# A change to a kernel

A Trainium2 kernel in raw Bass. Each change is traced through the code before it is run; then its result is given, and at the end why.

## The inputs

From the reference program:

~~~python
kernel_name = 'mk_xattn_ffn_d1_seqx_r8_1e18ba'
~~~

The reference program's inputs, by name, type and shape:

~~~text
x: float32 [4, 512, 128]
ctx_768: float32 [4, 77, 96]
L0_xattn_Wq: float32 [128, 128]
L0_xattn_bq: float32 [128]
L0_xattn_Wkv: float32 [256, 96]
L0_xattn_bkv: float32 [256]
L0_xattn_Wo: float32 [128, 128]
L0_xattn_bo: float32 [128]
L0_ffn_gate_w: float32 [8, 128]
L0_ffn_wg: float32 [8, 512, 128]
L0_ffn_wu: float32 [8, 512, 128]
L0_ffn_wd: float32 [8, 128, 512]
~~~

## The kernel

This version passes the check below. Parts that the changes do not touch are left out, as marked.

~~~python
from contextlib import ExitStack
import concourse.bass as bass
from concourse import mybir
ALU = mybir.AluOpType
ACT = mybir.ActivationFunctionType
F32 = mybir.dt.float32
F32R = mybir.dt.float32r
BF16 = mybir.dt.bfloat16
U32 = mybir.dt.uint32
X = mybir.AxisListType.X
P = 128
B, L, D = 4, 512, 128
LT = L // P
NT = B * LT
M, C = 77, 96
H, DH = 16, 8
G = 4
QD = H // G
E, I, TOPK = 8, 512, 2
IC = I // P
EPS = 1e-5
SCALE = float(DH) ** -0.5
ROW_HI, ROW_LO, ROW_KLO, ROW_MAX = 0, 8, 16, 24
SPAN = B * L + P
TILES = B * L * TOPK // P + E - 1
DUMMY = TILES - B * L * TOPK // P
ROWW = D + 2
RET = B * L * TOPK
LAST = TILES - 1
BEFORE = 5
STAGED = 4
WARM = 24
FILL = {"T": 6, "Y": 16}
PHASE_AT = (0, 8, 16, TILES)
PHASE_BATCHES = (2, 3, 4)
for _n in range(2):
    assert (PHASE_BATCHES[_n] * L * TOPK - E * (P - 1)) // P >= PHASE_AT[_n + 1]
PHASE_MAX = max(b - a for a, b in zip(PHASE_AT, PHASE_AT[1:]))
EULER = 2.718281828459045
YR = 4
def xattn_moe(nc, x, ctxT, wq, bq, stack, wk, wv, wo, bo, gateT, wgu, wd, low, out):
    xg = nc.dram_tensor("xg", (E * SPAN + DUMMY * P, ROWW), F32, kind="Internal").ap()
    yr = nc.dram_tensor("yr", (RET + P, D), F32, kind="Internal").ap()
    with ExitStack() as ctx:
        def sb(name, shape, dt=F32):
            return ctx.enter_context(nc.sbuf_tensor(name, shape, dt))
        def sem(name):
            return ctx.enter_context(nc.semaphore(name))
        xb = sb("xb", [P, B, LT, D])
        ctxT_s = sb("ctxT_s", [C + 1, B * M])
        wq_s = sb("wq_s", [D, D])
        bq_s = sb("bq_s", [P, 1])
        stack_s = sb("stack_s", [P, 2, QD, P], F32R)
        wk_s = sb("wk_s", [C + 1, QD, P])
        wv_s = sb("wv_s", [C + 1, D])
        wo_s = sb("wo_s", [D, D])
        bo_s = sb("bo_s", [P, D])
        gateT_s = sb("gateT_s", [D, E])
# ... lines 59 to 62 left out
        KS, KS_AT = QD * (B - 1) * G * M, E * 2 * 2 * I - QD * (B - 1) * G * M
        wd_s = sb("wd_s", [P, E, IC * D])
        ident = sb("ident", [P, P])
        before = sb("before", [P, P], BF16)
# ... lines 67 to 71 left out
        lane = sb("lane", [P, E])
        ret_row = sb("ret_row", [P, NT, TOPK])
        stat = sb("stat", [P, LT, 6])
        mv1 = sb("mv1", [P, B, LT, 2])
# ... lines 76 to 81 left out
        Q_AT = 4
# ... lines 83 to 86 left out
        def keys(b):
            return ks[:, :, b] if b < B - 1 else ks_last[:]
        vp = sb("vp", [M, B, 2, 2, G, 32])
        nmx = sb("nmx", [P, 2, LT, G, QD])
        nmp = sb("nmp", [P, 2, LT, 2, G * QD], F32R)
        nmT = sb("nmT", [2 * H, 2, L], F32R)
        ER = 4
        ex = sb("ex", [M, ER, 2, L])
        osb = sb("osb", [P, 2, L])
        stack_in = osb[:].rearrange("p a (i r) -> p a i r", r=P)
        rd = sb("rd", [P, 2, LT, 2 * G])
        an = sb("an", [P, LT, 2, 2 * G, DH])
        anT = sb("anT", [D, L])
        x2_even = sb("x2_even", [P, 2, LT, D])
        x2 = [x2_even[:, 0], xb[:, 1], x2_even[:, 1], xb[:, 3]]
        stat2 = sb("stat2", [P, LT, 6])
        mv2 = sb("mv2", [P, LT, 2])
        ve2 = sb("ve2", [P, LT])
        rstd2 = sb("rstd2", [P, LT])
        xs = sb("xs", [P, NT, TOPK, ROWW])
        xn = xs[:, :, 0, 0:D].rearrange("p (b t) d -> p b t d", b=B)
        yb = xs[:].rearrange("p t k w -> p (t k w)")[:, 0:NT * TOPK * D].rearrange("p (t k d) -> p t k d", k=TOPK, d=D)
        x2T = sb("x2T", [D, L])
        lg = sb("lg", [P, LT, E])
        top = sb("top", [P, LT, 8])
        topi = sb("topi", [P, LT, 8], U32)
        topf = sb("topf", [P, LT, TOPK])
        pick = sb("pick", [P, TOPK, LT, E])
        chosen = sb("chosen", [P, LT, E], BF16)
        gap = sb("gap", [P, LT])
        gexp = sb("gexp", [P, LT])
        gden = sb("gden", [P, LT])
        head = sb("head", [P, E])
        pos = sb("pos", [P, LT, E])
        posk = sb("posk", [P, TOPK, LT, E])
        rowf = sb("rowf", [P, TOPK, LT])
        row = sb("row", [P, NT, TOPK], U32)
        base = sb("base", [P, E])
        steps128 = sb("steps128", [1, NT])
        tile_no = sb("tile_no", [1, TILES])
        count = sb("count", [1, E])
        more = sb("more", [1, E, NT])
        ntile = sb("ntile", [1, E])
        used = sb("used", [1, E + 1])
# ... lines 131 to 139 left out
        blkf = sb("blkf", [1, PHASE_MAX])
        tile_expert = sb("tile_expert", [1, TILES], U32)
        tile_block = sb("tile_block", [1, TILES], U32)
        pad_at = sb("pad_at", [1, E], U32)
        padrow = sb("padrow", [P, ROWW])
        warm = sb("warm", [P, 1])
        xt = xb[:, 0].rearrange("p t d -> p (t d)")[:, 0:2 * ROWW].rearrange("p (n w) -> p n w", n=2)
        ysb = xb[:, 2, 0:YR]
        ehi, elo = qs[1][:, 0, 0:2 * P].rearrange("p (n m) -> p n m", n=2), qs[1][:, 1, 0:2 * P].rearrange("p (n m) -> p n m", n=2)
        meta = sb("meta", [P, TILES, 2])
        sg, hid, hT = qt, osb, xnT
        ridx = sb("ridx", [P, YR], U32)
        work = [ctx.enter_context(nc.psum_tensor(f"work{n}", [P, 512], F32)) for n in range(3)]
        opv = ctx.enter_context(nc.psum_tensor("opv", [P, 512], F32))
        st = ctx.enter_context(nc.psum_tensor("st", [P, G, 512], F32))
        s_x = [sem(f"s_xin{b}") for b in range(B)]
        s_wk = sem("s_wk"); s_wq = sem("s_wq"); s_wvo = sem("s_wvo"); s_wgu = [sem(f"s_wgu{e}") for e in range(E)]; s_wd = sem("s_wd")
        s_id = sem("s_id"); s_cst = sem("s_cst"); s_pool = sem("s_pool")
        s_dve = sem("s_dve")
        s_stat1 = sem("s_stat1"); s_rstd1 = sem("s_rstd1"); s_xn = sem("s_xn"); s_xb = sem("s_xb")
        s_kps = sem("s_kps"); s_kr = sem("s_kr"); s_ksr = sem("s_ksr"); s_kz = sem("s_kz")
        s_ks = sem("s_ks"); s_ks2 = sem("s_ks2")
        s_vps = sem("s_vps"); s_vp = sem("s_vp")
        s_xT = sem("s_xT"); s_xnT = sem("s_xnT")
        s_stack = sem("s_stack"); s_sel = sem("s_sel"); s_lowg = sem("s_lowg"); s_low = sem("s_low"); s_pq = sem("s_pq"); s_qlo = sem("s_qlo"); s_q = sem("s_q"); s_qt = sem("s_qt"); s_qs = sem("s_qs")
        s_l = sem("s_l"); s_mx = sem("s_mx"); s_nt = sem("s_nt"); s_nmp = sem("s_nmp"); s_nm = sem("s_nm")
        s_nmd = [sem(f"s_nmd{n}") for n in range(2)]
        s_s = sem("s_s"); s_e = sem("s_e"); s_pv = sem("s_pv"); s_osb = sem("s_osb")
        s_ot = sem("s_ot"); s_an = sem("s_an"); s_at = sem("s_at"); s_anT = sem("s_anT")
        s_wo = sem("s_wo"); s_x2 = sem("s_x2"); s_stat2 = sem("s_stat2"); s_rstd2 = sem("s_rstd2")
        s_xs = sem("s_xs"); s_x2t = sem("s_x2t"); s_x2T = sem("s_x2T")
        s_g = sem("s_g"); s_lg = sem("s_lg"); s_gap = sem("s_gap"); s_gexp = sem("s_gexp"); s_prob = sem("s_prob")
        s_chosen = sem("s_chosen"); s_rk = sem("s_rk"); s_pos = sem("s_pos"); s_row = sem("s_row")
        s_disp = [sem(f"s_disp{b}") for b in range(B)]; s_out = sem("s_out")
        s_warm = sem("s_warm"); s_pad = sem("s_pad"); s_padw = sem("s_padw"); s_tab = sem("s_tab")
        s_ld = [sem(f"s_ld{n}") for n in range(2)]
        s_meta = sem("s_meta")
        s_t = sem("s_t"); s_eT = sem("s_eT"); s_elo = sem("s_elo"); s_whi = sem("s_whi"); s_wlo = sem("s_wlo"); s_wlo2 = sem("s_wlo2"); s_gate = sem("s_gate"); s_up = sem("s_up")
        s_silu = sem("s_silu"); s_hid = sem("s_hid"); s_h = sem("s_h"); s_hT = sem("s_hT")
        s_d = sem("s_d"); s_y = sem("s_y")
        s_ret = [sem(f"s_ret{n}") for n in range(YR)]
        s_ks3 = sem("s_ks3"); s_end = sem("s_end"); s_second = sem("s_second");
        s_yb = [sem(f"s_yb{n}") for n in range(B)]
        s_fin = sem("s_fin")
        PAIRS, EARLY = H // 2, 3
        split_at = dict(zip((3, 6, 7, 9, 25, 26, 27, 28), range(E)))
        ON_POOL = Q_AT
        def to_scores(b):
            rest = ([("Q", b, i) for i in range(QD)] +
                    [("R", b, lt, i) for lt in range(LT) for i in range(QD)] + [("T", b)])
            at = 12 if b else 21
            return rest[:at] + [("X", b + 1), ("P", b + 1)] * (b + 1 < B) + rest[at:]
        def from_values(b):
            return [[("O", b, 0)], [("O", b, 1)], [("A", b)], [("W", b)], [], [("N2", b), ("Y", b)],
                    [("G", b), ("G2", b), ("G3", b)], [("K", b)]]
        steps = [("M", 0), ("KP", 0), ("N", 0), ("KP", 1), ("KP", 2), ("KP", 3), ("X", 0), ("KB", 0), ("P", 0), ("KB", 1), ("KB", 2), ("KB", 3)]
        first = to_scores(0)
        steps += first[:1] + [("M", 1)] + first[1:4] + [("N", 1)] + first[4:] + [("VP", 0)]
        queue = []
        for n in range(B * PAIRS + 1):
# ... lines 200 to 202 left out
            if n == 0 or (n + EARLY) % PAIRS == 0:
                nxt = (n + EARLY) // PAIRS + 1
                if nxt < B:
                    queue += to_scores(nxt)
            ahead = 4 if j in (2, 4, 6) else 3
            steps += [s for s in queue[:ahead] if s[0] != "T"]
            if n and n % 2 == 0:
# ... lines 210 to 225 left out
        for c, piece in enumerate(([("O", last, 1)], [("A", last)], [("W", last)], [("N2", last)], [("Y", last)], [("G", last), ("G2", last)],
                                   [("G3", last), ("K", last)], [("TB", 2)])):
            steps += [("L", c)] + piece
        steps += [("L", c) for c in range(8, PHASE_AT[2] + 2)]
        tail = {("O", last, 1), ("A", last), ("W", last), ("Y", last), ("G", last), ("K", last)}
        reader = {"X": (s_xnT, lambda b: b + 1), "P": (s_qt, lambda b: b + 1), "Q": (s_qs, lambda b, i: QD * b + i + 1),
                  "R": (s_mx, lambda b, lt, i: NT * b + QD * lt + i + 1), "T": (s_nm, lambda b: b + 1),
                  "O": (s_an, lambda b, h: 2 * b + h + 1), "A": (s_anT, lambda b: b + 1),
                  "W": (s_x2, lambda b: b + 1), "Y": (s_x2T, lambda b: b + 1),
                  "G": (s_lg, lambda b: b + 1), "K": (s_pos, lambda b: b + 1)}
        uses = [s for s in steps if s[0] in reader]
        bank, earlier, held = {}, {}, [None, None, None]
        for n, s in enumerate(uses):
            bank[s] = 2 if s in tail else n % 3
            earlier[s] = held[bank[s]]
            held[bank[s]] = s
        def read_out(eng, s):
            if s:
                who, value = reader[s[0]]
                eng.wait_ge(who, value(*s[1:]))
        free = [[s for s in uses if bank[s] == n][-1] for n in range(2)]
        def claim(eng, s):
            read_out(eng, earlier[s])
            return work[bank[s]]
        FIRST, STOP, UNROLL = PHASE_AT[2] + 2, LAST, 4
        assert (STOP - FIRST) % UNROLL == 0 and UNROLL % YR == 0
        def pipeline(eng, step):
            with eng.Fori(0, (STOP - FIRST) // UNROLL) as i:
                for c in range(UNROLL):
                    step(UNROLL * i + FIRST + c, FIRST + c)
            for t in range(STOP, LAST + 3):
                step(t, t)
        def at_least(eng, s, value):
            if not isinstance(value, int) or value > 0:
                eng.wait_ge(s, value)
        block = ctx.enter_context(nc.Block())
        @block.sync
        def _(sp):
            def load_x(b):
                sp.dma_start(xb[:, b], x[b].rearrange("(t p) d -> p t d", p=P)).then_inc(s_x[b], 16)
            def load_wgu(e):
                sp.dma_start(wgu_s[:, e % STAGED, :], wgu[e]).then_inc(s_wgu[e], 16)
            load_x(0)
            for dst, src in ((ctxT_s[0:C], ctxT[0:C]), (wk_s[0:C], wk[0:C])):
                sp.dma_start(dst, src).then_inc(s_wk, 16)
            for b in range(1, B):
                load_x(b)
            for e in range(STAGED):
                load_wgu(e)
            for b in range(B):
                sp.wait_ge(s_nm, b + 1)
                for n in range(2):
                    sp.dma_start(qs[b % 2][ROW_MAX + n:P:32, :, :].bitcast(F32),
                                 nmT[H * n:H * n + H, b % 2, :].bitcast(F32)).then_inc(s_nmd[b % 2], 16)
                if b == 0:
                    for e in range(E):
                        sp.dma_start(wd_s[:, e, :], wd[e]).then_inc(s_wd, 16)
                    sp.wait_ge(s_pad, 1)
                    sp.dma_start(xg[E * SPAN:E * SPAN + P * DUMMY, :].rearrange("(n p) w -> p n w", p=P),
                                 padrow[:, None, :].to_broadcast([P, DUMMY, ROWW])).then_inc(s_padw, 16)
                if b == 1:
                    for e in range(STAGED, E):
                        sp.wait_ge(s_wlo, e - STAGED + 1)
                        load_wgu(e)
            blocks = xg.rearrange("(n p) w -> n p w", p=P)
            def load(t, c):
                blk = sp.value_load(tile_block[0:1, bass.ds(t, 1)], min_val=0, max_val=E * SPAN // P + DUMMY - 1)
                at_least(sp, s_t, t - 1)
                at_least(sp, s_meta, t - 1)
                sp.dma_start(xt[:, c % 2, :],
                             blocks[bass.ds(blk, 1)].rearrange("a p w -> (a p) w")).then_inc(s_ld[c % 2], 16)
            def pads():
                sp.wait_ge(s_end, 1)
                for e in range(E):
                    at = sp.value_load(pad_at[0:1, e:e + 1], min_val=e * SPAN, max_val=e * SPAN + B * L)
                    sp.dma_start(xg[bass.ds(at, P), :], padrow[:]).then_inc(s_padw, 16)
            for t in range(FIRST):
                if t == PHASE_AT[0]:
                    sp.wait_ge(s_tab, 1)
                    sp.wait_ge(s_x2, 1)
                    for b in range(PHASE_BATCHES[0]):
                        sp.wait_ge(s_disp[b], 16 * LT * TOPK)
                elif t == PHASE_AT[1]:
                    sp.wait_ge(s_tab, 2)
                    sp.wait_ge(s_disp[2], 16 * LT * TOPK)
                elif t == PHASE_AT[2] - 5:
                    pads()
                elif t == PHASE_AT[2]:
                    sp.wait_ge(s_tab, 3)
                    sp.wait_ge(s_disp[3], 16 * LT * TOPK)
                    sp.wait_ge(s_padw, 16 * (E + 1))
                load(t, t)
            with sp.Fori(FIRST // 2, (TILES - 1) // 2) as i:
                for c in range(2):
                    load(2 * i + c, FIRST + c)
            load(LAST, LAST)
            for n in range(YR):
                sp.wait_ge(s_ret[n], 16 * ((TILES + YR - 1 - n) // YR))
            for b in range(B):
                sp.dma_start(yb[:, LT * b:LT * b + LT].rearrange("p t k d -> p t (k d)"),
                             yr[TOPK * L * b:TOPK * L * (b + 1), :].rearrange("(t p k) d -> p t (k d)", p=P, k=TOPK)).then_inc(s_yb[b], 16)
            for b in range(B):
                sp.wait_ge(s_fin, 2 * b + 2)
                sp.dma_start(out[b].rearrange("(t p) d -> p t d", p=P), x2[b]).then_inc(s_out, 16)
            sp.wait_ge(s_out, 16 * B)
        @block.gpsimd
        def _(pool):
            pool.memset(ident[:], 0.0).then_inc(s_pool, 1)
            pool.memset(before[:], 1.0).then_inc(s_pool, 1)
            pool.wait_ge(s_pool, 1)
            pool.affine_select(out=ident[:], in_=ident[:], compare_op=ALU.not_equal, fill=1.0, base=0,
                               pattern=[[-1, P]], channel_multiplier=1).then_inc(s_id, 1)
            pool.memset(negpow[:], -0.5).then_inc(s_pool, 1)
            pool.memset(low_rows[:], -1.0).then_inc(s_pool, 1)
            pool.memset(stack_in, 0.0).then_inc(s_pool, 1)
            pool.wait_ge(s_pool, 4)
            pool.affine_select(out=low_rows[:], in_=low_rows[:], compare_op=ALU.is_ge, fill=0.0, base=-ROW_KLO,
                               pattern=[[-32, G]], channel_multiplier=1).then_inc(s_lowg, 1)
            pool.wait_ge(s_lowg, 1)
            pool.affine_select(out=low_rows[:], in_=low_rows[:], compare_op=ALU.is_ge, fill=0.0, base=ROW_KLO + DH - 1,
                               pattern=[[32, G]], channel_multiplier=-1).then_inc(s_lowg, 1)
            pool.wait_ge(s_pool, 5)
            for first in (ROW_HI, ROW_LO, ROW_KLO):
                rows = stack_in[:, int(first == ROW_LO)].rearrange("p i (g r) -> p i g r", g=G)[:, :, :, first:first + DH]
                pool.affine_select(out=rows, in_=rows, compare_op=ALU.not_equal, fill=1.0, base=0,
                                   pattern=[[-G * DH, QD], [-DH, G], [-1, DH]], channel_multiplier=1).then_inc(s_sel, 1)
            pool.memset(vp[:], 0.0).then_inc(s_pool, 1)
            done = 6
            def rstd_1(b):
                pool.wait_ge(s_stat1, b + 1)
                pool.tensor_tensor(rstd1[:, b], ve1[:, b], negpow[:], ALU.pow).then_inc(s_rstd1, 1)
            rstd_1(0)
            pool.wait_ge(s_pool, done)
            for j in range(2):
                pool.memset(vp[:, :, :, j, :, 16 * j + DH:16 * j + DH + 1], 1.0).then_inc(s_cst, 1)
            pool.affine_select(out=before[:], in_=before[:], compare_op=ALU.is_gt, fill=0.0, base=0,
                               pattern=[[1, P]], channel_multiplier=-1).then_inc(s_cst, 1)
            pool.memset(ones[:], 1.0).then_inc(s_cst, 1)
            pool.iota(lane[:], [[1, E]], base=0, channel_multiplier=0,
                      allow_small_or_imprecise_dtypes=True).then_inc(s_cst, 1)
            pool.iota(head[:], [[SPAN, E]], base=0, channel_multiplier=0,
                      allow_small_or_imprecise_dtypes=True).then_inc(s_cst, 1)
            pool.iota(ret_row[:], [[TOPK * P, NT], [1, TOPK]], base=0, channel_multiplier=TOPK,
                      allow_small_or_imprecise_dtypes=True).then_inc(s_cst, 1)
            rstd_1(1)
            pool.memset(padrow[:], 0.0).then_inc(s_pool, 1)
            done += 1
            pool.wait_ge(s_pool, done)
            pool.iota(padrow[:, D + 1:D + 2], [[0, 1]], base=RET, channel_multiplier=1,
                      allow_small_or_imprecise_dtypes=True).then_inc(s_pad, 1)
            pool.iota(base[:], [[SPAN, E]], base=0, channel_multiplier=0,
                      allow_small_or_imprecise_dtypes=True).then_inc(s_cst, 1)
            pool.iota(steps128[:], [[P, NT]], base=0, channel_multiplier=0,
                      allow_small_or_imprecise_dtypes=True).then_inc(s_cst, 1)
            pool.iota(tile_no[:], [[1, TILES]], base=0, channel_multiplier=0,
                      allow_small_or_imprecise_dtypes=True).then_inc(s_cst, 1)
            pool.memset(one8[:], 1.0).then_inc(s_cst, 1)
            pool.memset(euler[:], EULER).then_inc(s_pool, 1)
            pool.memset(used[:], 0.0).then_inc(s_cst, 1)
            pool.memset(taken[:], 0.0).then_inc(s_cst, 1)
            pool.memset(ks_last[:].bitcast(F32), 0.0).then_inc(s_pool, 1)
            done += 2
            pool.wait_ge(s_pool, done)
            pool.wait_ge(s_ksr, QD)
# ... lines 390 to 394 left out
            for b in range(B):
                if b >= 2:
                    rstd_1(b)
                pool.wait_ge(s_xn, b + 1)
                pool.tensor_tensor(xb[:, b], xb[:, b], bo_s[:, None, :].to_broadcast([P, LT, D]), ALU.add).then_inc(s_xb, 1)
                for e in ((), (), (0,), range(1, ON_POOL))[b]:
                    pool.wait_ge(s_whi, e + 1)
                    pool.tensor_tensor(wlo[:, e], wgu_s[:, e], whi[:, e].bitcast(F32), ALU.subtract).then_inc(s_wlo, 1)
            def rstd_2(b):
                pool.wait_ge(s_stat2, b + 1)
                if b:
                    pool.wait_ge(s_xs, b)
                pool.tensor_tensor(rstd2[:], ve2[:], negpow[:], ALU.pow).then_inc(s_rstd2, 1)
            def dispatch(b, n):
                t, k = LT * b + n // TOPK, n % TOPK
                pool.indirect_dma_start(out=xg, out_offset=bass.IndirectOffsetOnAxis(ap=row[:, t, k:k + 1], axis=0),
                                        in_=xs[:, t, k, :], in_offset=None).then_inc(s_disp[b], 16)
            def second(b):
                tb = slice(LT * b, LT * b + LT)
                pool.wait_ge(s_xs, b + 1)
                pool.tensor_copy(xs[:, tb, 1, 0:D], xs[:, tb, 0, 0:D]).then_inc(s_second, 1)
            def rows_ready(b):
                pool.wait_ge(s_second, b + 1)
                pool.wait_ge(s_prob, b + 1)
                pool.wait_ge(s_row, b + 1)
            last_row = pool.to_reg(RET - 1)
            def step(t, c):
                if c >= 2:
                    slot = (c - 2) % YR
                    pool.wait_ge(s_y, t - 1)
                    pool.nop(nofuse=True)
                    pool.indirect_dma_start(out=yr, out_offset=bass.IndirectOffsetOnAxis(ap=ridx[:, slot:slot + 1], axis=0),
                                            in_=ysb[:, slot, :], in_offset=None,
                                            bounds_check=last_row, oob_is_err=False).then_inc(s_ret[slot], 16)
            for b in range(B - 1):
                if b == 0:
                    rstd_2(b)
                second(b)
                rows_ready(b)
                for n in range(LT * TOPK):
                    if (b, n) in ((0, LT * TOPK - 1), (1, LT * TOPK - 2)):
                        rstd_2(b + 1)
                    if b == B - 2 and n == LT * TOPK - 1:
                        step(2, 2)
                    dispatch(b, n)
            b = B - 1
            rstd_2(b)
            step(3, 3)
            second(b)
# ... lines 444 to 449 left out
            between = {2: 7, 4: 8, 6: 9}
            for n in range(LT * TOPK):
                dispatch(b, n)
                if n in between:
# ... lines 454 to 458 left out
        def _(pe):
            pe.wait_ge(s_id, 1)
            def fill(count, to=st[:, 3]):
                for n in range(count):
                    nc.tensor.transpose(to[:, 0:P], ident[:], ident[:])
            down_expert = [pe.alloc_register(f"down_expert{n}") for n in range(2)]
            expert = {}
            def step(t, c):
                if c == -1:
                    read_out(pe, free[0])
                elif c == 0:
                    pe.wait_ge(s_e, PAIRS * B)
                    pe.wait_ge(s_wd, 16 * E)
                    pe.wait_ge(s_wlo, ON_POOL)
                    pe.wait_ge(s_wlo2, E - ON_POOL)
                elif c == 1:
                    pe.wait_ge(s_osb, 2 * B)
                elif c == 2:
                    read_out(pe, free[1])
                if c in PHASE_AT[:-1]:
                    pe.wait_ge(s_tab, PHASE_AT.index(c) + 1)
                if 0 <= c <= LAST:
                    e = pe.value_load(tile_expert[0:1, bass.ds(t, 1)], min_val=0, max_val=E - 1)
                    expert[c] = e
                    pe.wait_ge(s_elo, t + 1)
                    for n, done in ((0, s_gate), (1, s_up)):
                        whi_e, wlo_e = (w[:, bass.ds(e, 1), I * n:I * n + I].rearrange("p a n -> p (a n)") for w in (whi, wlo))
                        nc.tensor.matmul(st[:, 2 * n + c % 2, :], ehi[:, c % 2, :], whi_e, start=True, stop=False)
                        nc.tensor.matmul(st[:, 2 * n + c % 2, :], ehi[:, c % 2, :], wlo_e, start=False, stop=False)
                        nc.tensor.matmul(st[:, 2 * n + c % 2, :], elo[:, c % 2, :], whi_e, start=False, stop=True).then_inc(done, 1)
                if c + 1 <= LAST:
                    pe.wait_ge(s_ld[(c + 1) % 2], 8 * (t + 1 - (c + 1) % 2) + 16)
                    nc.tensor.transpose(work[0][:, 0:P], xt[:, (c + 1) % 2, 0:D], ident[:]).then_inc(s_t, 1)
                if 1 <= c <= LAST + 1:
                    pe.wait_ge(s_hid, t)
                    at_least(pe, s_hT, t - 1)
                    for n in range(IC):
                        last = nc.tensor.transpose(opv[:, P * n:P * n + P], hid[:, (c + 1) % 2, P * n:P * n + P], ident[:])
                    last.then_inc(s_h, 1)
                if c >= 2:
                    if isinstance(t, int) and STOP <= c < STOP + 2:
                        down_e = pe.value_load(tile_expert[0:1, t - 2:t - 1], min_val=0, max_val=E - 1)
                    elif not isinstance(t, int) and c < FIRST + 2:
                        down_e = bass.RuntimeValue.of_register_unchecked(down_expert[c % 2], min_val=0, max_val=E - 1)
                    else:
                        down_e = expert[c - 2]
                    pe.wait_ge(s_hT, t - 1)
                    at_least(pe, s_y, t - 2)
                    for n in range(IC):
                        last = nc.tensor.matmul(work[1][:, 0:D], hT[:, c % 2, P * n:P * n + P],
                                                wd_s[:, bass.ds(down_e, 1), D * n:D * n + D].rearrange("p a n -> p (a n)"),
                                                start=(n == 0), stop=(n == IC - 1))
                    last.then_inc(s_d, 1)
                if c in (FIRST - 2, FIRST - 1, FIRST + UNROLL - 2, FIRST + UNROLL - 1):
                    pe.reg_mov(down_expert[c % 2], e)
            fill(WARM)
            for s in steps:
# ... lines 516 to 521 left out
                elif kind == "KP":
                    i = s[1]
                    pe.wait_ge(s_wk, 16 * 4)
                    nc.tensor.matmul(st[:, i, 0:B * M], wk_s[:, i, :], ctxT_s[:], start=True, stop=True).then_inc(s_kps, 1)
                elif kind == "VP":
                    pe.wait_ge(s_wvo, 16 * 5)
# ... lines 528 to 535 left out
                elif kind == "P":
                    pe.wait_ge(s_xnT, b + 1)
                    pe.wait_ge(s_wq, 16 * 2)
                    nc.tensor.matmul(w[:], wq_s[:], xnT[:, b % 2, :], start=True, stop=True).then_inc(s_pq, 1)
                elif kind == "Q":
                    i = s[2]
                    pe.wait_ge(s_stack, 1)
                    pe.wait_ge(s_qlo, b + 1)
                    nc.tensor.matmul(w[:], stack_s[:, 0, i, :], qhi[:], start=True, stop=False)
                    nc.tensor.matmul(w[:], stack_s[:, 1, i, :], qlo[:], start=False, stop=True).then_inc(s_q, 1)
                elif kind == "R":
                    lt, i = s[2], s[3]
# ... lines 548 to 553 left out
                    nc.tensor.matmul(w[:, 0:G * M], qs[b % 2][:, i, P * lt:P * lt + P],
                                     keys(b)[:, i].rearrange("p g m -> p (g m)"), start=True, stop=True).then_inc(s_l, 1)
                elif kind == "T":
                    fill(FILL["T"], w)
# ... lines 558 to 626 left out
        def _(act):
            def high_part(e):
                act.wait_ge(s_wgu[e], 16)
                if e == 0:
                    act.wait_ge(s_ks, 2 * QD)
                    act.wait_ge(s_ks2, 2 * QD)
                    act.wait_ge(s_ks3, G)
                elif e >= Q_AT:
                    act.wait_ge(s_s, PAIRS * (B - 1))
                nc.scalar.copy(whi[:, e], wgu_s[:, e % STAGED]).then_inc(s_whi, 1)
            def step(t, c):
                if c == -1:
                    act.wait_ge(s_s, PAIRS * B)
                if 0 <= c <= LAST:
                    act.wait_ge(s_gate, t + 1)
                    at_least(act, s_hid, t - 1)
                    nc.scalar.activation(sg[:, c % 2, :], st[:, c % 2, :], ACT.Silu).then_inc(s_silu, 1)
                if c + 1 <= LAST:
                    act.wait_ge(s_t, t + 2)
                    at_least(act, s_up, t)
                    nc.scalar.copy(ehi[:, (c + 1) % 2, :], work[0][:, 0:P]).then_inc(s_eT, 1)
                if c == -1:
                    act.wait_ge(s_pad, 1)
                    nc.scalar.activation(warm[:], padrow[:, 0:1], ACT.Silu).then_inc(s_warm, 1)
                if 1 <= c <= LAST + 1:
                    act.wait_ge(s_h, t)
                    at_least(act, s_d, t - 2)
                    nc.scalar.copy(hT[:, (c + 1) % 2, :], opv[:]).then_inc(s_hT, 1)
# ... lines 655 to 739 left out
        def _(dve):
            chain = [0]
            def link(ins):
                chain[0] += 1
                ins.then_inc(s_dve, 1)
                dve.wait_ge(s_dve, chain[0])
            V = nc.vector
            def stats1(b):
                dve.wait_ge(s_x[b], 16)
                for t in range(LT):
                    ins = V.bn_stats(stat[:, t, :], xb[:, b, t, :])
                link(ins)
                for t in range(LT):
                    ins = V.bn_aggr(mv1[:, b, t, :], stat[:, t, :])
                link(ins)
                V.tensor_scalar(ve1[:, b], mv1[:, b, :, 1], EPS, None, ALU.add).then_inc(s_stat1, 1)
            def norm1(b):
                dve.wait_ge(s_stat1, b + 1)
                dve.wait_ge(s_rstd1, b + 1)
                for t in range(LT):
                    ins = V.tensor_scalar(xn[:, b, t, :], xb[:, b, t, :], mv1[:, b, t, 0:1], rstd1[:, b, t:t + 1],
                                          ALU.subtract, ALU.mult)
                ins.then_inc(s_xn, 1)
            def low_part(e):
                dve.wait_ge(s_whi, e + 1)
                V.tensor_tensor(wlo[:, e], wgu_s[:, e % STAGED], whi[:, e].bitcast(F32), ALU.subtract).then_inc(s_wlo2, 1)
            def step(t, c):
                if c + 1 <= LAST:
                    dve.wait_ge(s_eT, t + 2)
                    at_least(dve, s_up, t)
                    V.tensor_tensor(elo[:, (c + 1) % 2, :], work[0][:, 0:P], ehi[:, (c + 1) % 2, :].bitcast(F32), ALU.subtract).then_inc(s_elo, 1)
                if 0 <= c <= LAST:
                    dve.wait_ge(s_silu, t + 1)
                    dve.wait_ge(s_up, t + 1)
                    at_least(dve, s_h, t - 1)
                    V.tensor_tensor(hid[:, c % 2, :], st[:, 2 + c % 2, :], sg[:, c % 2, :], ALU.mult).then_inc(s_hid, 1)
                if c >= 2:
                    dve.wait_ge(s_d, t - 1)
                    slot = (c - 2) % YR
                    at_least(dve, s_ret[slot], 16 // YR * (t - 2 - slot))
                    dve.wait_ge(s_meta, t - 1)
                    V.tensor_copy(ridx[:, slot:slot + 1], meta[:, bass.ds(t - 2, 1), 1])
                    V.tensor_scalar(ysb[:, slot, :], work[1][:, 0:D], meta[:, bass.ds(t - 2, 1), 0], None, ALU.mult).then_inc(s_y, 1)
                if c + 1 <= LAST:
                    dve.wait_ge(s_ld[(c + 1) % 2], 8 * (t + 1 - (c + 1) % 2) + 16)
                    V.tensor_copy(meta[:, bass.ds(t + 1, 1), :].rearrange("p a w -> p (a w)"), xt[:, (c + 1) % 2, D:D + 2]).then_inc(s_meta, 1)
            def table(p):
                first, n, left = PHASE_AT[p], PHASE_AT[p + 1] - PHASE_AT[p], p < len(PHASE_AT) - 2
                js = PHASE_BATCHES[p] * L // P
                link(V.tensor_tensor(count[:], head[0:1, :], base[0:1, :], ALU.subtract))
                sizes = steps128[:, 1:js + 1] if left else steps128[:, 0:js]
                link(V.tensor_tensor(more[:, :, 0:js], count[:, :, None].to_broadcast([1, E, js]),
                                     sizes[:, None, :].to_broadcast([1, E, js]), ALU.is_ge if left else ALU.is_gt))
                link(V.tensor_reduce(ntile[:], more[:, :, 0:js], X, ALU.add))
                link(V.tensor_tensor(ntile[:], ntile[:], used[:, 0:E], ALU.subtract))
                V.tensor_tensor(moved[:], used[:, 1:E + 1], used[:, 0:E], ALU.subtract)
                link(V.tensor_scalar(skip[:], ntile[:], -1.0, float(SPAN // P), ALU.mult, ALU.add))
                V.tensor_tensor(skip[:], skip[:], moved[:], ALU.add)
                link(V.tensor_tensor_scan(tile_end[:], one8[:], ntile[:], 0.0, ALU.mult, ALU.add))
                link(V.tensor_tensor(ended[:, 0:n], tile_end[:, None, :].to_broadcast([1, n, E]),
                                     tile_no[:, 0:n, None].to_broadcast([1, n, E]), ALU.is_le))
                V.tensor_reduce(expf[:, 0:n], ended[:, 0:n], X, ALU.add)
                link(V.tensor_tensor(skipped[:, 0:n], ended[:, 0:n], skip[:, None, :].to_broadcast([1, n, E]), ALU.mult))
                link(V.tensor_reduce(blkf[:, 0:n], skipped[:, 0:n], X, ALU.add))
                link(V.tensor_scalar(blkf[:, 0:n], blkf[:, 0:n], used[:, 0:1], None, ALU.add))
                if left:
                    link(V.tensor_scalar(taken[:, 1:E + 1], tile_end[:], float(n), None, ALU.min))
                    link(V.tensor_tensor(used[:, 0:E], used[:, 0:E], taken[:, 1:E + 1], ALU.add))
                    link(V.tensor_tensor(used[:, 0:E], used[:, 0:E], taken[:, 0:E], ALU.subtract))
                V.tensor_scalar(tile_expert[:, first:first + n], expf[:, 0:n], float(E - 1), None, ALU.min)
                V.tensor_tensor(tile_block[:, first:first + n], blkf[:, 0:n], tile_no[:, 0:n], ALU.add).then_inc(s_tab, 1)
            dve.wait_ge(s_lowg, 2)
            V.tensor_reduce(low_row[:], low_rows[:], X, ALU.add).then_inc(s_low, 1)
            for i in range(QD):
                V.memset(ks[:, i].rearrange("p b g m -> p (b g m)").bitcast(F32), 0.0).then_inc(s_kz, 1)
            for s in steps:
                kind = s[0]
                b = s[1]
                w = work[bank[s]] if s in bank else None
                if kind == "M":
                    stats1(b)
# ... lines 821 to 828 left out
                elif kind == "KP":
# ... lines 830 to 833 left out
                    V.scalar_tensor_tensor(kr[:, i, :], kr[:, i, :].bitcast(F32), k_lo, st[:, i, 0:B * M],
                                           ALU.mult, ALU.add).then_inc(s_ksr, 1)
                elif kind == "KB":
                    i = s[1]
# ... lines 838 to 845 left out
                elif kind == "R":
# ... lines 847 to 849 left out
                    V.tensor_reduce(nmx[:, b % 2, lt, :, i], w[:, 0:G * M].rearrange("p (g m) -> p g m", g=G),
                                    X, ALU.max, negate=True).then_inc(s_mx, 1)
                elif kind == "T":
                    m = nmx[:, b % 2].rearrange("p t g i -> p t (g i)")
                    dve.wait_ge(s_mx, NT * (b + 1))
                    link(V.tensor_copy(nmp[:, b % 2, :, 0], m))
                    V.tensor_tensor(nmp[:, b % 2, :, 1], m, nmp[:, b % 2, :, 0].bitcast(F32), ALU.subtract).then_inc(s_nmp, 1)
# ... lines 857 to 865 left out
                elif kind == "W":
                    dve.wait_ge(s_wo, b + 1)
                    dve.wait_ge(s_xb, b + 1)
                    V.tensor_tensor(x2[b], w[:].rearrange("p (t d) -> p t d", t=LT), xb[:, b], ALU.add).then_inc(s_x2, 1)
                    dve.wait_ge(s_x2, b + 1)
                    for t in range(LT):
                        ins = V.bn_stats(stat2[:, t, :], x2[b][:, t, :])
# ... lines 873 to 876 left out
                    if b:
                        dve.wait_ge(s_rstd2, b)
                    V.tensor_scalar(ve2[:], mv2[:, :, 1], EPS, None, ALU.add).then_inc(s_stat2, 1)
                elif kind == "N2":
                    dve.wait_ge(s_rstd2, b + 1)
# ... lines 882 to 886 left out
                elif kind == "G":
# ... lines 888 to 900 left out
                    link(ins)
                    link(V.tensor_copy(topf[:], topi[:, :, 0:TOPK]))
                elif kind == "G2":
                    for k in range(TOPK):
                        ins = V.tensor_tensor(pick[:, k], topf[:, :, k:k + 1].to_broadcast([P, LT, E]),
                                              lane[:, None, :].to_broadcast([P, LT, E]), ALU.is_equal)
                    link(ins)
                    V.tensor_tensor(chosen[:], pick[:, 0], pick[:, 1], ALU.add).then_inc(s_chosen, 1)
                elif kind == "G3":
                    dve.wait_ge(s_gexp, b + 1)
                    link(V.tensor_scalar(gden[:], gexp[:], 1.0, None, ALU.add))
                    tb = slice(LT * b, LT * b + LT)
                    link(V.reciprocal(xs[:, tb, 0, D], gden[:]))
                    V.tensor_tensor(xs[:, tb, 1, D], gexp[:], xs[:, tb, 0, D], ALU.mult)
                    V.tensor_copy(xs[:, tb, :, D + 1], ret_row[:, tb, :]).then_inc(s_prob, 1)
                elif kind == "K":
                    tb = slice(LT * b, LT * b + LT)
                    dve.wait_ge(s_rk, b + 1)
                    link(V.tensor_tensor(pos[:], w[:, 0:LT * E].rearrange("p (t e) -> p t e", t=LT),
                                         head[:, None, :].to_broadcast([P, LT, E]), ALU.add))
                    V.tensor_tensor(head[:], head[:], w[:, LT * E:LT * E + E], ALU.add).then_inc(s_pos, 1)
                    for k in range(TOPK):
                        ins = V.tensor_tensor(posk[:, k], pick[:, k], pos[:], ALU.mult)
                    link(ins)
                    for k in range(TOPK):
                        ins = V.tensor_reduce(rowf[:, k], posk[:, k], X, ALU.add)
                    link(ins)
                    V.tensor_copy(row[:, tb, :], rowf[:].rearrange("p k t -> p t k")).then_inc(s_row, 1)
                    if b == B - 1:
                        V.tensor_copy(pad_at[:], head[0:1, :]).then_inc(s_end, 1)
            pipeline(dve, step)
            for b in range(B):
                dve.wait_ge(s_yb[b], 16)
                for k in range(TOPK):
                    V.tensor_tensor(x2[b], x2[b], yb[:, LT * b:LT * b + LT, k, :], ALU.add).then_inc(s_fin, 1)
                    dve.wait_ge(s_fin, 2 * b + k + 1)
def _layout(inputs):
    import numpy as np
    f = np.float32
    x = np.ascontiguousarray(inputs["x"])
    c = np.asarray(inputs["ctx_768"])
    ctxT = np.ones((C + 1, B * M), f)
    ctxT[:C] = c.reshape(B * M, C).T
    Wq, bq = np.asarray(inputs["L0_xattn_Wq"]), np.asarray(inputs["L0_xattn_bq"])
    Wkv, bkv = np.asarray(inputs["L0_xattn_Wkv"]), np.asarray(inputs["L0_xattn_bkv"])
    stack = np.zeros((P, 2, QD, P), f)
    wk = np.zeros((C + 1, QD, P), f); wv = np.zeros((C + 1, D), f)
    for h in range(H):
        i, g = divmod(h, G)
        for first in (ROW_HI, ROW_LO, ROW_KLO):
            r = 32 * g + first
            stack[DH * h:DH * h + DH, int(first == ROW_LO), i, r:r + DH] = np.eye(DH, dtype=f)
            wk[:C, i, r:r + DH] = Wkv[2 * DH * h:2 * DH * h + DH].T
            wk[C, i, r:r + DH] = bkv[2 * DH * h:2 * DH * h + DH]
        wk[C, i, 32 * g + ROW_MAX:32 * g + ROW_MAX + 2] = 1.0
        wv[:C, DH * h:DH * h + DH] = Wkv[2 * DH * h + DH:2 * DH * h + 2 * DH].T
        wv[C, DH * h:DH * h + DH] = bkv[2 * DH * h + DH:2 * DH * h + 2 * DH]
    low = np.zeros((P, 1), f)
    for g in range(G):
        low[32 * g + ROW_KLO:32 * g + ROW_KLO + DH, 0] = -1.0
    Wo = np.asarray(inputs["L0_xattn_Wo"])
    wo = np.zeros((D, D), f)
    for hf in range(2):
        for g in range(G):
            for j in range(2):
                h = G * (2 * hf + j) + g
                r = 64 * hf + (2 * g + j) * DH
                wo[r:r + DH] = Wo[:, DH * h:DH * h + DH].T
    bo = np.ascontiguousarray(np.broadcast_to(np.asarray(inputs["L0_xattn_bo"]), (P, D)))
    gateT = np.ascontiguousarray(np.asarray(inputs["L0_ffn_gate_w"]).T)
    wg, wu, wd = (np.asarray(inputs["L0_ffn_" + n]) for n in ("wg", "wu", "wd"))
    wgu = np.ascontiguousarray(np.concatenate([wg.transpose(0, 2, 1), wu.transpose(0, 2, 1)], axis=2))
    wdT = np.ascontiguousarray(wd.transpose(0, 2, 1).reshape(E, IC, P, D).transpose(0, 2, 1, 3).reshape(E, P, IC * D))
    return dict(x=x, ctxT=ctxT, wq=np.ascontiguousarray(Wq.T), bq=np.ascontiguousarray(bq.reshape(D, 1)), stack=stack, wk=wk, wv=wv, wo=wo, bo=bo, gateT=gateT, wgu=wgu, wd=wdT, low=low)
def kernel(**inputs):
    import concourse.bacc as _bacc
    from concourse.bass_utils import run_bass_kernel_spmd as _run
    nc = _bacc.Bacc("TRN2", target_bir_lowering=False, num_devices=1)
    arrays = _layout(inputs)
    args = {n: nc.dram_tensor(n + "_dram", a.shape, F32, kind="ExternalInput").ap() for n, a in arrays.items()}
    out = nc.dram_tensor("out_dram", (B, L, D), F32, kind="ExternalOutput").ap()
    xattn_moe(nc, out=out, **args)
    r = _run(nc, [{n + "_dram": a for n, a in arrays.items()}], core_ids=[0])
    return r.results[0]["out_dram"]
~~~

## The check

Each version is built for the chip and then run in the instruction-level simulator with its race detector on. The run must end, and the outputs must be finite and agree with the reference within bounds. A version can fail by a data race, a semaphore race, a deadlock, NaN or inf, wrong values, a read of memory that it has not written, or a refusal by the build. The simulator fills memory that was never written with NaN and refuses most reads of bytes that still belong to an earlier tile.

## Change 1, to the kernel above

~~~diff
--- before.py
+++ after.py
@@ -25,7 +25,7 @@
 TILES = B * L * TOPK // P + E - 1
 DUMMY = TILES - B * L * TOPK // P
 ROWW = D + 2
-RET = B * L * TOPK
+TOKENS = B * L
 LAST = TILES - 1
 BEFORE = 5
 STAGED = 4
@@ -40,7 +40,7 @@
 YR = 4
 def xattn_moe(nc, x, ctxT, wq, bq, stack, wk, wv, wo, bo, gateT, wgu, wd, low, out):
     xg = nc.dram_tensor("xg", (E * SPAN + DUMMY * P, ROWW), F32, kind="Internal").ap()
-    yr = nc.dram_tensor("yr", (RET + P, D), F32, kind="Internal").ap()
+    out_rows = out.rearrange("b l d -> (b l) d")
     with ExitStack() as ctx:
         def sb(name, shape, dt=F32):
             return ctx.enter_context(nc.sbuf_tensor(name, shape, dt))
@@ -105,7 +105,6 @@
         rstd2 = sb("rstd2", [P, LT])
         xs = sb("xs", [P, NT, TOPK, ROWW])
         xn = xs[:, :, 0, 0:D].rearrange("p (b t) d -> p b t d", b=B)
-        yb = xs[:].rearrange("p t k w -> p (t k w)")[:, 0:NT * TOPK * D].rearrange("p (t k d) -> p t k d", k=TOPK, d=D)
         x2T = sb("x2T", [D, L])
         lg = sb("lg", [P, LT, E])
         top = sb("top", [P, LT, 8])
@@ -177,10 +176,8 @@
         s_t = sem("s_t"); s_eT = sem("s_eT"); s_elo = sem("s_elo"); s_whi = sem("s_whi"); s_wlo = sem("s_wlo"); s_wlo2 = sem("s_wlo2"); s_gate = sem("s_gate"); s_up = sem("s_up")
         s_silu = sem("s_silu"); s_hid = sem("s_hid"); s_h = sem("s_h"); s_hT = sem("s_hT")
         s_d = sem("s_d"); s_y = sem("s_y")
-        s_ret = [sem(f"s_ret{n}") for n in range(YR)]
+        s_added = sem("s_added")
         s_ks3 = sem("s_ks3"); s_end = sem("s_end"); s_second = sem("s_second");
-        s_yb = [sem(f"s_yb{n}") for n in range(B)]
-        s_fin = sem("s_fin")
         PAIRS, EARLY = H // 2, 3
         split_at = dict(zip((3, 6, 7, 9, 25, 26, 27, 28), range(E)))
         ON_POOL = Q_AT
@@ -272,7 +269,12 @@
                 load_x(b)
             for e in range(STAGED):
                 load_wgu(e)
+            def store_x2(b):
+                sp.wait_ge(s_x2, b + 1)
+                sp.dma_start(out[b].rearrange("(t p) d -> p t d", p=P), x2[b]).then_inc(s_out, 16)
             for b in range(B):
+                if b >= 2:
+                    store_x2(b - 2)
                 sp.wait_ge(s_nm, b + 1)
                 for n in range(2):
                     sp.dma_start(qs[b % 2][ROW_MAX + n:P:32, :, :].bitcast(F32),
@@ -305,11 +307,14 @@
                     sp.wait_ge(s_x2, 1)
                     for b in range(PHASE_BATCHES[0]):
                         sp.wait_ge(s_disp[b], 16 * LT * TOPK)
+                    store_x2(2)
                 elif t == PHASE_AT[1]:
                     sp.wait_ge(s_tab, 2)
                     sp.wait_ge(s_disp[2], 16 * LT * TOPK)
                 elif t == PHASE_AT[2] - 5:
                     pads()
+                elif t == PHASE_AT[1] + 1:
+                    store_x2(3)
                 elif t == PHASE_AT[2]:
                     sp.wait_ge(s_tab, 3)
                     sp.wait_ge(s_disp[3], 16 * LT * TOPK)
@@ -319,14 +324,7 @@
                 for c in range(2):
                     load(2 * i + c, FIRST + c)
             load(LAST, LAST)
-            for n in range(YR):
-                sp.wait_ge(s_ret[n], 16 * ((TILES + YR - 1 - n) // YR))
-            for b in range(B):
-                sp.dma_start(yb[:, LT * b:LT * b + LT].rearrange("p t k d -> p t (k d)"),
-                             yr[TOPK * L * b:TOPK * L * (b + 1), :].rearrange("(t p k) d -> p t (k d)", p=P, k=TOPK)).then_inc(s_yb[b], 16)
-            for b in range(B):
-                sp.wait_ge(s_fin, 2 * b + 2)
-                sp.dma_start(out[b].rearrange("(t p) d -> p t d", p=P), x2[b]).then_inc(s_out, 16)
+            sp.wait_ge(s_added, 16 * TILES)
             sp.wait_ge(s_out, 16 * B)
         @block.gpsimd
         def _(pool):
@@ -365,13 +363,13 @@
                       allow_small_or_imprecise_dtypes=True).then_inc(s_cst, 1)
             pool.iota(head[:], [[SPAN, E]], base=0, channel_multiplier=0,
                       allow_small_or_imprecise_dtypes=True).then_inc(s_cst, 1)
-            pool.iota(ret_row[:], [[TOPK * P, NT], [1, TOPK]], base=0, channel_multiplier=TOPK,
+            pool.iota(ret_row[:], [[P, NT], [0, TOPK]], base=0, channel_multiplier=1,
                       allow_small_or_imprecise_dtypes=True).then_inc(s_cst, 1)
             rstd_1(1)
             pool.memset(padrow[:], 0.0).then_inc(s_pool, 1)
             done += 1
             pool.wait_ge(s_pool, done)
-            pool.iota(padrow[:, D + 1:D + 2], [[0, 1]], base=RET, channel_multiplier=1,
+            pool.iota(padrow[:, D + 1:D + 2], [[0, 1]], base=TOKENS, channel_multiplier=1,
                       allow_small_or_imprecise_dtypes=True).then_inc(s_pad, 1)
             pool.iota(base[:], [[SPAN, E]], base=0, channel_multiplier=0,
                       allow_small_or_imprecise_dtypes=True).then_inc(s_cst, 1)
@@ -417,15 +415,20 @@
                 pool.wait_ge(s_second, b + 1)
                 pool.wait_ge(s_prob, b + 1)
                 pool.wait_ge(s_row, b + 1)
-            last_row = pool.to_reg(RET - 1)
+            last_row = pool.to_reg(TOKENS - 1)
             def step(t, c):
                 if c >= 2:
                     slot = (c - 2) % YR
+                    if c - 2 in PHASE_AT:
+                        pool.wait_ge(s_out, 16 * PHASE_BATCHES[PHASE_AT.index(c - 2)])
+                    at_least(pool, s_added, 16 * (t - 2))
+                    pool.nop(nofuse=True)
                     pool.wait_ge(s_y, t - 1)
                     pool.nop(nofuse=True)
-                    pool.indirect_dma_start(out=yr, out_offset=bass.IndirectOffsetOnAxis(ap=ridx[:, slot:slot + 1], axis=0),
+                    pool.indirect_dma_start(out=out_rows, out_offset=bass.IndirectOffsetOnAxis(ap=ridx[:, slot:slot + 1], axis=0),
                                             in_=ysb[:, slot, :], in_offset=None,
-                                            bounds_check=last_row, oob_is_err=False).then_inc(s_ret[slot], 16)
+                                            bounds_check=last_row, oob_is_err=False,
+                                            compute_op=ALU.add).then_inc(s_added, 16)
             for b in range(B - 1):
                 if b == 0:
                     rstd_2(b)
@@ -776,7 +779,7 @@
                 if c >= 2:
                     dve.wait_ge(s_d, t - 1)
                     slot = (c - 2) % YR
-                    at_least(dve, s_ret[slot], 16 // YR * (t - 2 - slot))
+                    at_least(dve, s_added, 16 * (t - 1 - YR))
                     dve.wait_ge(s_meta, t - 1)
                     V.tensor_copy(ridx[:, slot:slot + 1], meta[:, bass.ds(t - 2, 1), 1])
                     V.tensor_scalar(ysb[:, slot, :], work[1][:, 0:D], meta[:, bass.ds(t - 2, 1), 0], None, ALU.mult).then_inc(s_y, 1)
@@ -929,11 +932,6 @@
                     if b == B - 1:
                         V.tensor_copy(pad_at[:], head[0:1, :]).then_inc(s_end, 1)
             pipeline(dve, step)
-            for b in range(B):
-                dve.wait_ge(s_yb[b], 16)
-                for k in range(TOPK):
-                    V.tensor_tensor(x2[b], x2[b], yb[:, LT * b:LT * b + LT, k, :], ALU.add).then_inc(s_fin, 1)
-                    dve.wait_ge(s_fin, 2 * b + k + 1)
 def _layout(inputs):
     import numpy as np
     f = np.float32
~~~

### Trace

1. The hunks, in order.
- `RET` becomes `TOKENS = B * L` = 2048.
- The DRAM buffer `yr` goes; `out_rows` is a flat [2048, 128] view of `out`.
- The view `yb` on `xs` goes.
- `s_ret[0..3]`, `s_yb` and `s_fin` go; one `s_added` arrives.
- SP gains `store_x2(b)`: it waits on `s_x2`, copies `x2[b]` to `out[b]` and adds 16 to `s_out`. It is called at loop trips b=2 and b=3 for stores 0 and 1, at t=0 for store 2, and at t=9 for store 3.
- SP's final read of `yr` and store go; it waits on `s_added` and `s_out`.
- `ret_row` and the index column of `padrow` now hold token numbers.
- Pool's step waits on `s_out` and `s_added`, then scatters `ysb` with `compute_op=ALU.add`.
- DVE's slot wait moves to `s_added`; its final adds go.

2. Row numbers. `pattern=[[P, NT], [0, TOPK]]` with channel multiplier 1 gives 128·t + p, the row of token (t, p) in `out_rows`. Both k entries name the same row. A pad row holds 2048 + p, and `last_row` = 2047 with `oob_is_err=False` drops it. Could one DMA name a row twice? A tile is one block of one expert, and a token's two picks are two different experts, so rows within one scatter are distinct. The Trainium skill's DMA page requires exactly that for accumulate-add.

3. Legality. An accumulating DMA must be issued from GpSimd by that page, and it is. Both ends are F32, `ysb` is in SBUF and `out` in DRAM. The nop/wait layout around the indirect DMA matches the earlier form.

4. Accumulate against accumulate. Tiles of different experts can name the same token, and the page says a read-modify-write holds nothing in between. Pool's `at_least(pool, s_added, 16 * (t - 2))`: at t=2 there is no wait; at t=3 it is 16, one add done; at t=20 it is 288, eighteen done; at t=40 it is 608, thirty-eight done. Add n is issued only after n adds have landed, so each count of `s_added` has a single meaning. SP's final `16 * TILES` = 624 is the whole total for 39 adds.

5. Slot reuse on DVE. Step t writes slot (t-2)%4, last used by add t-6. `16 * (t - 1 - YR)` at t=6 is 16, so add 0 is done; at t=20 it is 240, so adds 0..14 are done, including add 14. `ridx` shares the same slot index and the same wait, so `ysb` and `ridx` are both covered.

6. Is `x2[b]` intact when stored? x2[0] and x2[2] are halves of `x2_even`; x2[1] = `xb[:, 1]` and x2[3] = `xb[:, 3]`. `xt` lies on `xb[:, 0]` and `ysb` on `xb[:, 2]`. Nothing printed overwrites them after W, and the in-place final adds are gone. `store_x2` waits `s_x2` at b+1, which DVE raises in program order.

7. Deadlock? Store 0 sits before SP's wait `s_nm >= 3`, and scores of batch 2 start at pair n=16. `("W", 0)` is an early piece of `from_values(0)`, whose exact placement is partly left out; it has to precede the pieces K of that batch, and nothing printed makes W0 need the nmT copy of batch 2. Store 1 likewise. Store 3 at t=9 waits for W of batch 3, which stands at `("L", 2)`, while load 9 is first needed by PE at c=8. The `elif` for 9 differs from 8, 11 and 16, so it is reached. No cycle is seen in the printed lines.

8. Which rows are added before which stores? Tiles 0..7 come from the table over `PHASE_BATCHES[0]` = 2 batches with `is_ge` on full blocks, so only batches 0 and 1 appear; tiles 8..15 need three batches; from 16 on, four. Pool waits `s_out` at c-2 = 0, 8, 16 for 32, 48, 64. Within the Fori, c=18 repeats the 64 wait, which is harmless. The index for c-2=39 never arises, since c stops at 40. The thresholds thus match the intended batches by count.

9. Does the count identify the stores? `s_out` receives 16 from each of four DMAs issued on SP. Does anything on SP wait for store 0 or 1 before store 2 is issued? At b=2 and b=3 it waits `s_x2` and `s_nm`; at t=0 it waits `s_tab`, `s_x2` and `s_disp[0..1]`, then `store_x2(2)` waits `s_x2 >= 3` and issues. None of those comes from a completion of store 0 or 1. Nothing waits on `s_out` except Pool's step and SP's end.

10. Pool's first wait, at `step(2, 2)`, follows dispatch 6 of batch 2. Store 2 needs only W of batch 2 and the first table and dispatches; it has no edge from Pool's wait. So three DMAs can be outstanding when Pool tests `s_out >= 32`. For example 11 + 11 + 10 of the three can give 32 while store 0 is still writing. The DMA page is explicit that completion is not FIFO per issuing engine, and that two DMAs in flight on one semaphore let a threshold pass before the earlier has fully landed. Sharing SP's queue does not close this.

11. Is there a later edge that closes it? Pool then waits `s_y >= 1`, which descends from load 0, issued on SP after store 2; that orders store 2's issue before the scatter but not behind the wait for 32. It even lets store 2's increments come first. The second threshold may repeat the pattern: 48 at c=10, while store 3 is issued at t=9 with no wait for stores 0..2. 64 is unambiguous, being the whole total.

12. Does an ambiguous wait matter for memory? If 32 is met wrongly, that wait by itself does not order add 0, which reads and writes rows of `out[0]`, after store 0's writes. In likely timing store 0 finishes long before, so values would come out right; the defect is one of order. The rest of the kernel avoids this form: `s_x`, `s_wgu`, `s_disp` are per transfer group and `s_ld` alternates.

13. Weighing. Indices, slots, accumulation order, store sources and progress all close. What stays open is `pool.wait_ge(s_out, 32)`, which increments from a later store, unordered with the wait, can meet. That exists in program structure on every schedule, and would be met first as a semaphore race. A pass would require the checker to treat SP's DMAs as completing in order. The forecast is a semaphore race on `s_out`.

Verdict before the run: it fails with a semaphore race (chance of passing: 21 in 100).

### Result

The version failed with a semaphore race.

~~~text
SemaphoreRace: Pool (I-752) waits for semaphore $178 s_out >= 32, which can be met by SP (I-87) (incremented it to 16), SP (I-92) (incremented it to 32) and also by SP (I-92) (incremented it to 32), SP (I-101) (incremented it to 48): on hardware the wait may pass after either.
~~~

## Trying a fix

Step 10 found it: Pool I-752 wants `s_out >= 32`, meant for SP I-87 and I-92 (stores 0 and 1), but I-92 and I-101 (store 2) can supply it. One semaphore per store names each completion.

~~~diff
--- before.py
+++ after.py
@@ -170,5 +170,5 @@
         s_g = sem("s_g"); s_lg = sem("s_lg"); s_gap = sem("s_gap"); s_gexp = sem("s_gexp"); s_prob = sem("s_prob")
         s_chosen = sem("s_chosen"); s_rk = sem("s_rk"); s_pos = sem("s_pos"); s_row = sem("s_row")
-        s_disp = [sem(f"s_disp{b}") for b in range(B)]; s_out = sem("s_out")
+        s_disp = [sem(f"s_disp{b}") for b in range(B)]; s_out = [sem(f"s_out{b}") for b in range(B)]
         s_warm = sem("s_warm"); s_pad = sem("s_pad"); s_padw = sem("s_padw"); s_tab = sem("s_tab")
         s_ld = [sem(f"s_ld{n}") for n in range(2)]
@@ -272,5 +272,5 @@
             def store_x2(b):
                 sp.wait_ge(s_x2, b + 1)
-                sp.dma_start(out[b].rearrange("(t p) d -> p t d", p=P), x2[b]).then_inc(s_out, 16)
+                sp.dma_start(out[b].rearrange("(t p) d -> p t d", p=P), x2[b]).then_inc(s_out[b], 16)
             for b in range(B):
                 if b >= 2:
@@ -326,5 +326,6 @@
             load(LAST, LAST)
             sp.wait_ge(s_added, 16 * TILES)
-            sp.wait_ge(s_out, 16 * B)
+            for b in range(B):
+                sp.wait_ge(s_out[b], 16)
         @block.gpsimd
         def _(pool):
@@ -421,5 +422,7 @@
                     slot = (c - 2) % YR
                     if c - 2 in PHASE_AT:
-                        pool.wait_ge(s_out, 16 * PHASE_BATCHES[PHASE_AT.index(c - 2)])
+                        phase = PHASE_AT.index(c - 2)
+                        for n in range(((0,) + PHASE_BATCHES)[phase], PHASE_BATCHES[phase]):
+                            pool.wait_ge(s_out[n], 16)
                     at_least(pool, s_added, 16 * (t - 2))
                     pool.nop(nofuse=True)
~~~

Each `s_out[b]` receives only one store's 16, so no other store can meet its wait. Pool waits for stores 0 and 1 before add 0, store 2 before add 8 and store 3 before add 16. Three extra semaphores are fewer than the change removed. The remaining risks are a hidden order fault around `out`, a left-out reader of a removed name, and progress through left-out steps; the printed lines show none. Chance of passing: 85 in 100.

The patched version passed the check.

The pass confirms that one semaphore per store removes the reported race and that no deadlock or wrong value stood behind it; the patched version was not run on a chip. It cures the fault: Pool still waits for stores 0 and 1, then 2, then 3, and store 3 may still overlap the earlier adds. Nothing of the change is given up. No message names the wait for 48.

## Why change 1 failed

The rule is in the Trainium skill's DMA page: the completions of one issuing engine are not first in, first out, so with several DMAs in flight on one semaphore a partial count can be filled by another of them and does not by itself say which have landed. Before the change the four stores shared `s_out` too, but only `16 * B` was awaited.

The trace in hindsight. The forecast was right, and step 10 decided it. Step 11 is false in "issued at t=9 with no wait for stores 0..2": at t=8 SP waits `s_disp[2]` for 128, and Pool issues that batch's last dispatch after `step(2, 2)`, so store 3 follows the wait for 32. Stores 0 and 1 can make up that 32, so that wait by itself does not show store 2 complete. Step 12's timing, "store 0 finishes long before", is a guess, and step 7 leans on left-out placement; the run of the patched version met no deadlock there. No message names a data race on `out`; the run of change 1 reported only the semaphore race.

To carry over. When a change makes one engine wait on a partial count of a semaphore that several DMAs increment, check that every DMA outside that count is ordered after the wait, or after the completion of all the DMAs that the count stands for; where one is not, wait for the full total, or give each group of DMAs that is awaited together its own semaphore.
